# A change to a kernel

A Trainium2 kernel in Tile for eight cores. Each change is traced through the code before it is run; then its result is given, and at the end why.

## The inputs

From the reference program:

~~~python
kernel_name = 'mk_adj_preln_d2_adj_r2_860890'
~~~

The reference program's inputs, by name, type and shape, before any split over the cores:

~~~text
x: bfloat16 [2048, 256]
adj: bfloat16 [2048, 2048]
L0_gnn_W: bfloat16 [256, 256]
L0_gnn_attn_l: bfloat16 [256, 1]
L0_gnn_attn_r: bfloat16 [256, 1]
L1_gnn_W1: bfloat16 [256, 64]
L1_gnn_W2: bfloat16 [64, 64]
L1_gnn_W3: bfloat16 [256, 64]
L1_gnn_U1: bfloat16 [2, 256, 256]
L1_gnn_U2: bfloat16 [2, 256, 256]
L1_gnn_U3: bfloat16 [2, 256, 256]
L1_gnn_gamma: bfloat16 [256]
L1_gnn_beta: bfloat16 [256]
~~~

## The kernel

This version passes the check below. Lines that stand in the diff are not repeated here, as marked.

~~~python
import math
import numpy as np
import concourse.bass as bass
from concourse import mybir
from concourse.masks import make_identity
AF = mybir.ActivationFunctionType
OP = mybir.AluOpType
AX = mybir.AxisListType
# ... lines 9 to 16 stand in the diff
    return {"x": (eight, None), "adj": (eight, None)}
def kernel(tc, ins, outs):
    nc = tc.nc
    V, S, G, T = nc.vector, nc.scalar, nc.gpsimd, nc.tensor
    S.preload_act_table_set("natural_log_exp_and_others")
    with (
        tc.sbuf_pool(name="p", bufs=1) as p,
        tc.sbuf_pool(name="w2", bufs=2) as w2,
        tc.psum_pool(name="pb", bufs=3) as pb,
        tc.psum_pool(name="pa", bufs=2) as pa,
    ):
        def mk(shape, dt, name):
            return p.tile(shape, dt, name=name)
        def big(shape, dt=f32):
            return pb.tile(shape, dt, name="big")
        def sm(shape, dt=f32):
            return pa.tile(shape, dt, name="sm")
        as_, aall = mk([128, 4], f32, "as_"), mk([128, 8, 4], f32, "aall")
        hs, hall = mk([128, 2, W], bf, "hs"), mk([128, 8, 2, W], bf, "hall")
        xs, xall = mk([128, 2, W], bf, "xs"), mk([128, 8, 2, W], bf, "xall")
        xas, xaall = mk([128, 2, W], bf, "xas"), mk([128, 8, 2, W], bf, "xaall")
        ks = [mk([64, 256], bf, "ks%d" % s) for s in range(2)]
        kall = [mk([65, 8, 256], bf, "kall%d" % s) for s in range(2)]
        fbs, fball = mk([128, 2, 512], bf, "fbs"), mk([128, 8, 2, 512], bf, "fball")
        css, csall = mk([128, 16], f32, "css"), mk([128, 16], f32, "csall")
        os_, oall = mk([128, 2, 256], bf, "os_"), mk([128, 8, 2, 256], bf, "oall")
        shared = [t[:] for t in (aall, hall, xall, xaall, fball, csall)] + [k[0:64] for k in kall]
        with (
            tc.manual_schedule(engines={ET.PE, ET.DVE, ET.Activation}),
            tc.collective(replica_groups=[list(range(8))], shared_outs=shared, sems=8) as cc,
# ... lines 47 to 57 stand in the diff
            alr = mk([128, 2, 2], bf, "alr")
            W1, W3 = mk([128, 2, 64], bf, "W1"), mk([128, 2, 64], bf, "W3")
            Wm2 = mk([64, 64], bf, "Wm2")
            gam, bet = mk([128, 256], bf, "gam"), mk([128, 256], bf, "bet")
            U = [mk([128, 2, 2, 256], bf, "U%d" % k) for k in range(3)]
            ld = nc.sync.dma_start
            ld(out=x[:], in_=ins["x"].rearrange("(t p) d -> p t d", p=128))
            ld(out=Ws[:], in_=ins["L0_gnn_W"].rearrange("(b p) o -> p b o", p=128))
            for k, nm in enumerate(("L0_gnn_attn_l", "L0_gnn_attn_r")):
                ld(out=alr[:, :, k:k + 1], in_=ins[nm].rearrange("(b p) o -> p b o", p=128))
            for t in range(2):
                ld(out=adj[:, t, :], in_=ins["adj"][t * 128:(t + 1) * 128, :])
            ld(out=W1[:], in_=ins["L1_gnn_W1"].rearrange("(b p) o -> p b o", p=128))
            ld(out=Wm2[:], in_=ins["L1_gnn_W2"][:, :])
            ld(out=W3[:], in_=ins["L1_gnn_W3"].rearrange("(b p) o -> p b o", p=128))
            for k in range(3):
# ... lines 74 to 176 stand in the diff
            rj, F2 = mk([128, 16], f32, "rj"), mk([128, 16], f32, "F2")
# ... lines 178 to 189 stand in the diff
                t1 = w2.tile([128, 4, 256], bf, name="t1")
                for k in range(4):
# ... lines 192 to 243 stand in the diff
                    for b in range(2):
                        T.matmul(pk[:, k, 0:256], lhsT=w[:, b, :], rhs=xt[:, b, :], start=b == 0, stop=b == 1)
                    if k:
# ... lines 247 to 285 stand in the diff
                        j = 8 * c + k
                        T.matmul(ps[:, k, :], lhsT=kf[0:65, j * 128:(j + 1) * 128], rhs=q[0:65, t * 128:(t + 1) * 128], start=True, stop=True)
                    S.activation(eT[:, t, 8 * c:8 * c + 8, :], ps[:], AF.Exp)
                def total(t):
# ... lines 290 to 377 stand in the diff
            fbT = [mk([128, 4, 256], bf, "fbT%d" % s) for s in range(2)]
            cs = mk([128, 2], f32, "cs")
            st = {}
            def smoothing(s, src_all, own, width):
                def colsum():
                    V.tensor_reduce(cs[:], csall[:].rearrange("p (r f) -> p f r", r=8), AX.X, OP.add)
                if s == 0:
                    fill.append(colsum)
                for t in range(2):
                    def mm(j, t=t):
                        if j == 0:
                            st["ps"] = sm([128, width])
                        if j < 16:
                            T.matmul(st["ps"][:], lhsT=adjT[:, j, t * 128:(t + 1) * 128], rhs=src_all[:, j // 2, j % 2, 0:width], start=j == 0, stop=False)
                        else:
                            T.matmul(st["ps"][:], lhsT=idb[:], rhs=own[:, t, 0:width], start=False, stop=True)
                    for j in range(17):
                        fill.append(lambda j=j, mm=mm: mm(j))
                    def evac(t=t):
                        ps = st["ps"]
                        if s == 0:
                            V.tensor_scalar(rc[:, t, 0:1], ps[:, 256:257], 1e-12, None, OP.max)
                            V.tensor_scalar(rc[:, t, 1:2], cs[:, t:t + 1], 1.0, 1e-12, OP.add, OP.max)
                            V.reciprocal(rc[:, t, :], rc[:, t, :])
                    fill.append(evac)
                    for k in range(2):
                        def sc(t=t, k=k):
                            ps = st["ps"]
                            o = fbs if s == 0 else fb2
# ... lines 407 to 413 stand in the diff
                    def tr(t=t):
                        ps = sm([128, 4, 128], bf)
                        for b in range(4):
                            T.transpose(ps[:, b, :], o[:, t, b * 128:(b + 1) * 128], idb[:])
                        S.activation(fbT[s][:, :, t * 128:(t + 1) * 128], ps[:], AF.Copy)
                    fill.append(tr)
                    def zz(t=t):
                        ps = sm([128, 256])
                        for k in range(4):
# ... lines 423 to 475 stand in the diff
~~~

## The check

Each version is built for the chip and then run in the instruction-level simulator with its race detector on. The run must end, and the outputs must be finite and agree with the reference within bounds. A version can fail by a data race, a semaphore race, a deadlock, NaN or inf, wrong values, a read of memory that it has not written, or a refusal by the build. The simulator fills memory that was never written with NaN and refuses most reads of bytes that still belong to an earlier tile. Tile gives a tile its slot at its first write; tiles of one tag take their slots in the order in which the code first writes them, while other ready work may be reordered; a deadlock over slots is found when the kernel is built.

## Change 1, to the kernel above

~~~diff
--- before.py
+++ after.py
@@ -9,8 +9,8 @@
 ET = mybir.EngineType
 bf = mybir.dt.bfloat16
 f32 = mybir.dt.float32
-N_BIS = 9
-SPLIT = 9
+N_BIS = 8
+RANGE = math.log(20480.0)
 W = 258
 def input_shard_spec():
     eight = ("core_a", "core_b", "hbm")
@@ -47,11 +47,18 @@
         ):
             sems = list(cc.sems)
             def gather(dst, src):
+                waits.append(send(dst, src))
+                wait()
+            waits = []
+            def wait():
+                cc.wait_inc(*waits[0][:2], acquire=[waits[0][2]])
+                waits.pop(0)
+            def send(dst, src):
                 sem = sems.pop(0)
                 d = dst.rearrange("p r a b -> p r (a b)") if len(dst.shape) == 4 else dst
                 s = src.rearrange("p a b -> p (a b)") if len(src.shape) == 3 else src
                 n = cc.remote_dma_broadcast_einops(d, s, remote_sem=sem, repeat="R p f -> S p R f")
-                cc.wait_inc(sem, n, acquire=[dst])
+                return sem, n, dst
             x = mk([128, 2, 256], bf, "x")
             adj = mk([128, 2, 2048], bf, "adj")
             Ws = mk([128, 2, 256], bf, "Ws")
@@ -74,103 +81,115 @@
                 ld(out=U[k][:], in_=ins["L1_gnn_U%d" % (k + 1)].rearrange("s (b p) o -> p s b o", p=128))
             ld(out=gam[:], in_=ins["L1_gnn_gamma"][:].partition_broadcast(128))
             ld(out=bet[:], in_=ins["L1_gnn_beta"][:].partition_broadcast(128))
+            TT = range(2)
             idf = mk([128, 128], f32, "idf")
             idb = mk([128, 128], bf, "idb")
+            idh = mk([128, N_BIS, 128], bf, "idh")
             make_identity(nc, idf[:])
-            V.tensor_copy(idb[:], idf[:])
             one = mk([128, 1], bf, "one")
-            V.memset(one[:], 1.0)
+            neg = mk([128, 1], bf, "neg")
+            sg = mk([128, 4], bf, "sg")
             eps = mk([128, 1], f32, "eps")
-            V.memset(eps[:], 1e-5)
-            for t in range(2):
-                V.memset(hs[:, t, 256:258], 1.0)
-                V.memset(xs[:, t, 256:258], 1.0)
-                V.memset(xas[:, t, 256:258], 1.0)
-            V.memset(as_[:, 3:4], 0.0)
-            for k in kall:
-                G.memset(k[64:65], 1.0)
-            cm = mk([128, N_BIS], f32, "cm")
-            cp = mk([128, N_BIS], f32, "cp")
-            for n in range(1, N_BIS):
-                G.memset(cm[:, n - 1:n], 2.0 ** -(n + 1))
-                G.memset(cp[:, n - 1:n], -(2.0 ** -(n + 1)))
-            G.memset(cm[:, N_BIS - 1:N_BIS], 2.0 ** -N_BIS)
-            G.memset(cp[:, N_BIS - 1:N_BIS], 0.0)
+            mid = mk([128, 1], f32, "mid")
+            G.memset(one[:], 1.0)
+            G.memset(neg[:], -1.0)
+            G.memset(sg[:], 0.0)
+            kq_ = [mk([128, 4], f32, "kq%d" % k) for k in TT]
+            for k in kq_:
+                G.memset(k[:], 0.0)
+            G.memset(eps[:], 1e-5)
+            G.memset(mid[:], -0.5 * RANGE)
+            for b in (hs, xs, xas):
+                G.memset(b[:, :, 256:258], 1.0)
+            G.memset(as_[:, 3:4], 0.0)
             fill = []
             def slot(k):
                 for _ in range(k):
                     if fill:
                         fill.pop(0)()
             def flush():
-                while fill:
-                    fill.pop(0)()
-            def ln_rstd(mv, nm):
-                rs = mk(list(mv.shape[:-1]), f32, nm + "rs")
-                S.activation(rs[:], mv[..., 1], AF.Ln, bias=eps[:])
-                S.activation(rs[:], rs[:], AF.Exp, scale=-0.5)
-                return rs
+                slot(len(fill))
             mv0 = mk([128, 2, 2], f32, "mv0")
             st0 = mk([128, 2, 6], f32, "st0")
             tmp0 = mk([128, 2, 256], f32, "tmp0")
             h0 = mk([128, 2, 256], bf, "h0")
-            for t in range(2):
-                V.bn_stats(st0[:, t, :], x[:, t, :])
-                V.bn_aggr(mv0[:, t, :], st0[:, t, :])
-            rs0 = ln_rstd(mv0, "l0")
+            rs0 = mk([128, 2], f32, "rs0")
             WT = mk([128, 2, 256], bf, "WT")
-            ps = sm([128, 2, 2, 128], bf)
+            Wa = mk([128, 2, 2], bf, "Wa")
+            h0T = mk([128, 2, 256], bf, "h0T")
+            V.bn_stats(st0[:, 0, :], x[:, 0, :])
+            V.bn_stats(st0[:, 1, :], x[:, 1, :])
+            V.bn_aggr(mv0[:, 0, :], st0[:, 0, :])
+            V.bn_aggr(mv0[:, 1, :], st0[:, 1, :])
+            V.tensor_copy(idb[:], idf[:])
+            S.activation(rs0[:], mv0[:, :, 1], AF.Ln, bias=eps[:])
+            S.activation(rs0[:], rs0[:], AF.Exp, scale=-0.5)
+            psw = sm([128, 2, 2, 128], bf)
             for t in range(2):
                 for b in range(2):
-                    T.transpose(ps[:, b, t, :], Ws[:, t, b * 128:(b + 1) * 128], idb[:])
+                    T.transpose(psw[:, b, t, :], Ws[:, t, b * 128:(b + 1) * 128], idb[:])
+            S.activation(WT[:], psw[:].rearrange("p b t i -> p b (t i)"), AF.Copy)
             for t in range(2):
                 V.tensor_scalar(tmp0[:, t, :], x[:, t, :], mv0[:, t, 0:1], 0.0, OP.subtract, OP.max)
-            S.activation(WT[:], ps[:].rearrange("p b t i -> p b (t i)"), AF.Copy)
-            V.tensor_scalar(h0[:, 0, :], tmp0[:, 0, :], rs0[:, 0:1], None, OP.mult)
-            V.tensor_scalar(h0[:, 1, :], tmp0[:, 1, :], rs0[:, 1:2], None, OP.mult)
-            Wa = mk([128, 2, 2], bf, "Wa")
             pw = sm([128, 2, 2])
             for b in range(2):
                 for o in range(2):
                     T.matmul(pw[:, b, :], lhsT=WT[:, o, b * 128:(b + 1) * 128], rhs=alr[:, o, :], start=o == 0, stop=o == 1)
             S.activation(Wa[:], pw[:], AF.Copy)
-            h0T = mk([128, 2, 256], bf, "h0T")
-            ps = sm([128, 2, 2, 128], bf)
-            for t in range(2):
+            ph0 = sm([128, 2, 2, 128], bf)
+            for t in range(2):
+                V.tensor_scalar(h0[:, t, :], tmp0[:, t, :], rs0[:, t:t + 1], None, OP.mult)
                 for b in range(2):
-                    T.transpose(ps[:, b, t, :], h0[:, t, b * 128:(b + 1) * 128], idb[:])
-            V.tensor_copy(h0T[:], ps[:].rearrange("p b t i -> p b (t i)"))
+                    T.transpose(ph0[:, b, t, :], h0[:, t, b * 128:(b + 1) * 128], idb[:])
+            V.tensor_copy(h0T[:], ph0[:].rearrange("p b t i -> p b (t i)"))
             pab = big([128, 2, 512])
             pa2 = sm([128, 2])
+            ph = big([128, 2, 512])
+            for b in range(2):
+                T.matmul(pab[:, 1, 0:256], lhsT=Wa[:, b, 1:2].to_broadcast([128, 128]), rhs=h0T[:, b, :], start=b == 0, stop=b == 1)
             for t in range(2):
                 for b in range(2):
                     T.matmul(pa2[:, t:t + 1], lhsT=h0T[:, b, t * 128:(t + 1) * 128], rhs=Wa[:, b, 1:2], start=b == 0, stop=b == 1)
-            for k in (1, 0):
-                for b in range(2):
-                    T.matmul(pab[:, k, 0:256], lhsT=Wa[:, b, k:k + 1].to_broadcast([128, 128]), rhs=h0T[:, b, :], start=b == 0, stop=b == 1)
-            a1b = mk([128, 256], f32, "a1b")
+            V.tensor_reduce(as_[:, 2:3], pab[:, 1, 0:256], AX.X, OP.max)
             V.tensor_copy(as_[:, 0:2], pa2[:])
-            V.tensor_reduce(as_[:, 2:3], pab[:, 1, 0:256], AX.X, OP.max)
-            gather(aall[:], as_[:])
-            S.activation(a1b[:], pab[:, 0, 0:256], AF.Copy)
-            ph = big([128, 2, 512])
+            waits.append(send(aall[:], as_[:]))
             for t in range(2):
                 for b in range(2):
                     T.matmul(ph[:, t, 0:256], lhsT=h0T[:, b, t * 128:(t + 1) * 128], rhs=Ws[:, b, :], start=b == 0, stop=b == 1)
-                if t:
-                    S.activation(hs[:, t, 0:256], ph[:, t, 0:256], AF.Copy)
+            V.tensor_copy(hs[:, 0, 0:256], ph[:, 0, 0:256])
+            S.activation(hs[:, 1, 0:256], ph[:, 1, 0:256], AF.Copy)
+            waits.append(send(hall[:], hs[:]))
+            wait()
+            wait()
+            for b in range(2):
+                T.matmul(pab[:, 0, 0:256], lhsT=Wa[:, b, 0:1].to_broadcast([128, 128]), rhs=h0T[:, b, :], start=b == 0, stop=b == 1)
+            a1b = mk([128, 256], f32, "a1b")
+            S.activation(a1b[:], pab[:, 0, 0:256], AF.Copy)
+            adjT = mk([128, 16, 256], bf, "adjT")
+            psT = [None, None]
+            def adjtr(g, t):
+                if t == 0:
+                    psT[g] = big([128, 8, 256], bf)
+                for k in range(8):
+                    j = 8 * g + k
+                    T.transpose(psT[g][:, k, t * 128:(t + 1) * 128], adj[:, t, j * 128:(j + 1) * 128], idb[:])
+            adjtr(0, 0)
+            adjtr(0, 1)
+            adjtr(1, 0)
+            adjtr(1, 1)
+            def adjev(q, eng):
+                src = psT[q // 2][:, 4 * (q % 2):4 * (q % 2) + 4, :]
+                if eng is V:
+                    V.tensor_copy(adjT[:, 4 * q:4 * q + 4, :], src)
                 else:
-                    V.tensor_copy(hs[:, t, 0:256], ph[:, t, 0:256])
-            gather(hall[:], hs[:])
-            adjT = mk([128, 16, 256], bf, "adjT")
-            for g in range(2):
-                ps = big([128, 8, 256], bf)
-                for k in range(8):
-                    for t in range(2):
-                        j = 8 * g + k
-                        T.transpose(ps[:, k, t * 128:(t + 1) * 128], adj[:, t, j * 128:(j + 1) * 128], idb[:])
-                V.tensor_copy(adjT[:, 8 * g:8 * g + 4, :], ps[:, 0:4, :])
-                S.activation(adjT[:, 8 * g + 4:8 * g + 8, :], ps[:, 4:8, :], AF.Copy)
+                    S.activation(adjT[:, 4 * q:4 * q + 4, :], src, AF.Copy)
+            adjev(0, V)
             xm1 = mk([128, 2, 256], f32, "xm1")
+            G.tensor_scalar(xm1[:], x[:], 1.0, None, OP.subtract)
+            for n in range(N_BIS):
+                G.tensor_scalar(idh[:, n, :], idf[:], 2.0 ** -(n + 2), None, OP.mult)
+            for k in kall:
+                G.memset(k[64:65], 1.0)
             a2x = mk([128, 1], f32, "a2x")
             bj = mk([128, 8, 2], f32, "bj")
             sp = mk([128, 256], f32, "sp")
@@ -178,12 +197,31 @@
             E2 = mk([128, 256], bf, "E2")
             V.tensor_reduce(a2x[:], aall[:, :, 2], AX.X, OP.max)
             V.tensor_scalar(sp[:], a1b[:], a2x[:], 0.0, OP.add, OP.max)
+            V.tensor_scalar(bj[:], aall[:, :, 0:2], a2x[:], None, OP.subtract)
             S.activation(E2[:], sp[:], AF.Exp, scale=-0.8)
-            V.tensor_scalar(bj[:], aall[:, :, 0:2], a2x[:], None, OP.subtract)
             bjf = bj[:].rearrange("p a b -> p (a b)")
             S.activation(rj[:], bjf, AF.Exp, scale=0.8)
             S.activation(F2[:], bjf, AF.Exp, scale=0.2)
-            V.tensor_scalar(xm1[:], x[:], 1.0, None, OP.subtract)
+            for q in range(1, 4):
+                adjev(q, S)
+            W1T = mk([64, 2, 128], bf, "W1T")
+            W12 = mk([128, 2, 64], bf, "W12")
+            psq = sm([64, 2, 128], bf)
+            for b in range(2):
+                T.transpose(psq[:, b, :], W1[:, b, :], idb[:])
+            S.activation(W1T[:], psq[:], AF.Copy)
+            pcs = big([128, 16])
+            for j in range(16):
+                for t in range(2):
+                    T.matmul(pcs[:, j:j + 1], lhsT=adj[:, t, j * 128:(j + 1) * 128], rhs=one[:], start=t == 0, stop=t == 1)
+            S.activation(css[:], pcs[:], AF.Copy)
+            pwq = big([128, 2, 64])
+            for b in range(2):
+                T.matmul(pwq[:, b, :], lhsT=W1T[:, b, :], rhs=Wm2[:], start=True, stop=True)
+            S.activation(W12[:], pwq[:], AF.Copy)
+            sem = sems.pop(0)
+            n = cc.remote_dma_broadcast_einops(csall[:], css[:], remote_sem=sem, rearrange="R p (S f) -> S p (R f)")
+            cc.wait_inc(sem, n, acquire=[csall[:]])
             po = [sm([128, 257]) for t in range(2)]
             t4 = mk([128, 16, 256], bf, "t4")
             for g in range(4):
@@ -192,52 +230,47 @@
                     j = 4 * g + k
                     V.tensor_scalar(t1[:, k, :], E2[:], rj[:, j:j + 1], F2[:, j:j + 1], OP.max, OP.mult)
                 V.tensor_tensor(t4[:, 4 * g:4 * g + 4, :], t1[:], adjT[:, 4 * g:4 * g + 4, :], OP.mult)
-            for t in range(2):
-                for j in range(16):
-                    T.matmul(po[t][:], lhsT=t4[:, j, t * 128:(t + 1) * 128], rhs=hall[:, j // 2, j % 2, 0:257], start=j == 0, stop=j == 15)
-            W1T = mk([64, 2, 128], bf, "W1T")
-            W12 = mk([128, 2, 64], bf, "W12")
-            ps = big([64, 2, 128], bf)
-            for b in range(2):
-                T.transpose(ps[:, b, :], W1[:, b, :], idb[:])
-            V.tensor_copy(W1T[:], ps[:])
-            pw = big([128, 2, 64])
-            for b in range(2):
-                T.matmul(pw[:, b, :], lhsT=W1T[:, b, :], rhs=Wm2[:], start=True, stop=True)
-            V.tensor_copy(W12[:], pw[:])
-            pcs = big([128, 16])
-            for j in range(16):
-                for t in range(2):
-                    T.matmul(pcs[:, j:j + 1], lhsT=adj[:, t, j * 128:(j + 1) * 128], rhs=one[:], start=t == 0, stop=t == 1)
+                for j in range(4 * g, 4 * g + 4):
+                    for t in range(2):
+                        T.matmul(po[t][:], lhsT=t4[:, j, t * 128:(t + 1) * 128], rhs=hall[:, j // 2, j % 2, 0:257], start=j == 0, stop=j == 15)
             x1 = mk([128, 2, 256], f32, "x1")
             rd = mk([128, 2], f32, "rd")
             mv1 = mk([128, 2, 2], f32, "mv1")
             st1 = mk([128, 2, 6], f32, "st1")
-            nmr = mk([128, 2], f32, "nmr")
             rs1 = mk([128, 2], f32, "rs1")
             xT = mk([128, 2, 256], bf, "xT")
+            ez = mk([128, 2, 256], f32, "ez")
+            rl = mk([128, 2, 256], f32, "rl")
             qT = [mk([65, 256], bf, "qT%d" % s) for s in range(2)]
-            for t in range(2):
+            for t in TT:
                 V.tensor_scalar(rd[:, t:t + 1], po[t][:, 256:257], 1e-9, None, OP.add)
-                V.reciprocal(rd[:, t:t + 1], rd[:, t:t + 1])
-                ez = w2.tile([128, 256], f32, name="ez")
-                rl = w2.tile([128, 256], f32, name="rl")
-                S.activation(ez[:], po[t][:, 0:256], AF.Exp, scale=rd[:, t:t + 1])
-                S.activation(rl[:], po[t][:, 0:256], AF.Relu, scale=rd[:, t:t + 1])
-                V.scalar_tensor_tensor(ez[:], ez[:], 1.0, xm1[:, t, :], OP.min, OP.add)
-                V.tensor_tensor(x1[:, t, :], ez[:], rl[:], OP.add)
+            V.reciprocal(rd[:], rd[:])
+            for t in TT:
+                S.activation(ez[:, t, :], po[t][:, 0:256], AF.Exp, scale=rd[:, t:t + 1])
+            V.scalar_tensor_tensor(rl[:, 1, :], po[1][:, 0:256], rd[:, 1:2], xm1[:, 1, :], OP.mult, OP.add)
+            S.activation(rl[:, 0, :], po[0][:, 0:256], AF.Relu, scale=rd[:, 0:1])
+            V.scalar_tensor_tensor(ez[:, 0, :], ez[:, 0, :], 1.0, xm1[:, 0, :], OP.min, OP.add)
+            V.tensor_tensor(rl[:, 1, :], rl[:, 1, :], xm1[:, 1, :], OP.max)
+            V.tensor_tensor(x1[:, 0, :], ez[:, 0, :], rl[:, 0, :], OP.add)
+            V.scalar_tensor_tensor(x1[:, 1, :], ez[:, 1, :], 1.0, rl[:, 1, :], OP.min, OP.add)
+            for t in TT:
                 V.bn_stats(st1[:, t, :], x1[:, t, :])
+            for t in TT:
                 V.bn_aggr(mv1[:, t, :], st1[:, t, :])
                 S.activation(rs1[:, t:t + 1], mv1[:, t, 1:2], AF.Ln, bias=eps[:])
                 S.activation(rs1[:, t:t + 1], rs1[:, t:t + 1], AF.Exp, scale=-0.5)
-            for t in range(2):
-                tmp = w2.tile([128, 256], f32, name="ez")
-                V.tensor_scalar(tmp[:], x1[:, t, :], mv1[:, t, 0:1], 0.0, OP.subtract, OP.max)
-                V.tensor_scalar(xs[:, t, 0:256], tmp[:], rs1[:, t:t + 1], None, OP.mult)
+            for t in TT:
+                V.tensor_scalar(ez[:, t, :], x1[:, t, :], mv1[:, t, 0:1], 0.0, OP.subtract, OP.max)
+            for t in TT:
+                V.tensor_scalar(xs[:, t, 0:256], ez[:, t, :], rs1[:, t:t + 1], None, OP.mult)
+            def xtr(src, dst, t):
                 ps = sm([128, 2, 128], bf)
                 for b in range(2):
-                    T.transpose(ps[:, b, :], xs[:, t, b * 128:(b + 1) * 128], idb[:])
-                S.activation(xT[:, :, t * 128:(t + 1) * 128], ps[:], AF.Copy)
+                    T.transpose(ps[:, b, :], src[:, t, b * 128:(b + 1) * 128], idb[:])
+                if t:
+                    V.tensor_copy(dst[:, :, t * 128:(t + 1) * 128], ps[:])
+                else:
+                    S.activation(dst[:, :, t * 128:(t + 1) * 128], ps[:], AF.Copy)
             def kq(s, xt):
                 pk = big([64, 2, 512])
                 for k, w in enumerate((W3, W12)):
@@ -247,39 +280,36 @@
                         S.activation(qT[s][0:64], pk[:, k, 0:256], AF.Copy)
                     else:
                         V.tensor_copy(ks[s][:], pk[:, k, 0:256])
+            for t in TT:
+                xtr(xs, xT, t)
             kq(0, xT)
-            gather(kall[0][0:64], ks[0][:])
-            gather(xall[:], xs[:])
+            waits.append(send(kall[0][0:64], ks[0][:]))
+            waits.append(send(xall[:], xs[:]))
+            wait()
+            wait()
             x1b = mk([128, 2, 256], f32, "x1b")
-            V.tensor_tensor(x1b[:], x1[:], bet[:, None, :].to_broadcast([128, 2, 256]), OP.add)
-            V.tensor_copy(css[:], pcs[:])
-            sem = sems.pop(0)
-            n = cc.remote_dma_broadcast_einops(csall[:], css[:], remote_sem=sem, rearrange="R p (S f) -> S p (R f)")
-            cc.wait_inc(sem, n, acquire=[csall[:]])
-            def attend(s, xx, dst):
+            G.tensor_tensor(x1b[:], x1[:], bet[:, None, :].to_broadcast([128, 2, 256]), OP.add)
+            eT = mk([128, 2, 16, 128], bf, "eT")
+            def attend(s, xx, finish):
                 nm = "a%d" % s
                 q = qT[s]
                 kf = kall[s][:].rearrange("p r i -> p (r i)")
-                m = mk([128, 2], f32, nm + "m")
                 nmx = mk([128, 2], bf, nm + "nmx")
                 mx = mk([128, 2, 2], f32, nm + "mx")
-                eT = mk([128, 2, 16, 128], bf, "eT")
-                c9 = mk([128, 2], f32, nm + "c9")
-                lr = mk([128, 2], f32, nm + "lr")
-                th = [mk([128, 1], f32, nm + "th%d" % t) for t in range(2)]
-                wm = mk([128, 2, N_BIS], f32, nm + "wm")
-                wd = mk([128, 2, N_BIS], f32, nm + "wd")
-                def rowmax(t, c):
+                nc9 = mk([128, 2], f32, nm + "nc9")
+                F = mk([128, 4], f32, nm + "F")
+                def row(t, c):
                     ps = big([128, 1024])
                     for h in range(2):
                         T.matmul(ps[:, h * 512:(h + 1) * 512], lhsT=q[0:64, t * 128:(t + 1) * 128], rhs=kf[0:64, c * 1024 + h * 512:c * 1024 + (h + 1) * 512], start=True, stop=True)
+                    return ps
+                def rowmax(t, c, ps):
                     V.tensor_reduce(mx[:, t, c:c + 1], ps[:], AX.X, OP.max)
-                def maxrow(t):
-                    V.tensor_tensor(m[:, t:t + 1], mx[:, t, 0:1], mx[:, t, 1:2], OP.max)
-                    V.tensor_scalar(nmx[:, t:t + 1], m[:, t:t + 1], -1.0, None, OP.mult)
+                def negmax(t):
+                    V.tensor_scalar(nmx[:, t:t + 1], mx[:, t, 0:1], mx[:, t, 1:2], -1.0, OP.max, OP.mult)
                     ps = sm([128, 128])
                     T.matmul(ps[:], lhsT=nmx[:, t:t + 1].to_broadcast([128, 128]), rhs=idb[:], start=True, stop=True)
-                    S.activation(q[64:65, t * 128:(t + 1) * 128], ps[64:65, :], AF.Copy)
+                    return ps
                 def expT(t, c):
                     ps = big([128, 8, 128])
                     for k in range(8):
@@ -290,88 +320,114 @@
                     ps = sm([128, 1])
                     for j in range(16):
                         T.matmul(ps[:], lhsT=eT[:, t, j, :], rhs=one[:], start=j == 0, stop=j == 15)
-                    S.activation(lr[:, t:t + 1], ps[:], AF.Ln, scale=0.1 / 2048)
-                    tb1 = w2.tile([128, 1], bf, name="tb1_%d" % t)
-                    S.activation(tb1[:], lr[:, t:t + 1], AF.Exp, scale=0.5)
-                    V.tensor_scalar(c9[:, t:t + 1], ps[:], 0.9, None, OP.mult)
-                    return tb1
-                def tables(t):
-                    S.activation(th[t][:], lr[:, t:t + 1], AF.Exp, scale=0.5)
-                    S.activation(wm[:, t, :], cm[:], AF.Exp, scale=lr[:, t:t + 1])
-                    S.activation(wd[:, t, :], cp[:], AF.Exp, scale=lr[:, t:t + 1])
-                    V.tensor_tensor(wd[:, t, :], wd[:, t, :], wm[:, t, :], OP.subtract)
-                dg = [None, None]
-                mask = [None, None]
-                tbs = [None, None]
-                def bcast(t, tb1):
-                    T.matmul(dg[t][:, 1, 0:128], lhsT=tb1[:].to_broadcast([128, 128]), rhs=idb[:], start=True, stop=True)
-                    tbs[t] = w2.tile([128, 128], bf, name="tb%d" % t)
-                    S.activation(tbs[t][:], dg[t][:, 1, 0:128], AF.Copy)
-                def half(t, h, final=False):
-                    j0, j1 = ((0, SPLIT), (SPLIT, 16))[h]
-                    if h == 0:
-                        mask[t] = w2.tile([128, 16, 128], bf, name="mask%d" % t)
-                    V.tensor_tensor(mask[t][:, j0:j1, :], eT[:, t, j0:j1, :], tbs[t][:, None, :].to_broadcast([128, j1 - j0, 128]), OP.is_ge)
-                    if not final:
-                        for j in range(j0, j1):
-                            T.matmul(dg[t][:, 0, 0:128], lhsT=eT[:, t, j, :], rhs=mask[t][:, j, :], start=j == 0, stop=j == 15)
-                def update(t, n):
-                    junk = w2.tile([128, 128], f32, name="junk")
-                    F = w2.tile([128, 1], f32, name="F%d" % t)
-                    v = w2.tile([128, 1], f32, name="v%d" % t)
-                    tb1 = w2.tile([128, 1], bf, name="tb1_%d" % t)
-                    V.tensor_tensor_reduce(junk[:], dg[t][:, 0, 0:128], idf[:], 1.0, 0.0, OP.mult, OP.add, F[:])
-                    V.tensor_scalar(v[:], F[:], c9[:, t:t + 1], wd[:, t, n - 1:n], OP.is_ge, OP.mult)
-                    V.scalar_tensor_tensor(tb1[:], v[:], wm[:, t, n - 1:n], th[t][:], OP.add, OP.mult)
+                    S.activation(nc9[:, t:t + 1], ps[:], AF.Copy, scale=-0.9)
+                ps00, ps01, ps10, ps11 = row(0, 0), row(0, 1), row(1, 0), row(1, 1)
+                rowmax(0, 0, ps00)
+                rowmax(0, 1, ps01)
+                pn = negmax(0)
+                S.activation(q[64:65, 0:128], pn[64:65, :], AF.Copy)
+                expT(0, 0)
+                rowmax(1, 0, ps10)
+                expT(0, 1)
+                rowmax(1, 1, ps11)
+                pn = negmax(1)
+                slot(FILL0)
+                mk1 = [w2.tile([128, 16, 128], bf, name="mf%d" % t) for t in TT]
+                def uni(t, c):
+                    V.tensor_scalar(mk1[t][:, 8 * c:8 * c + 8, :], eT[:, t, 8 * c:8 * c + 8, :], math.exp(-0.5 * RANGE), None, OP.is_ge)
+                dg = [None]
+                def sl(h):
+                    return slice(64 * h, 64 * h + 64)
+                def fmm(t, h, m, j0, j1):
+                    for j in range(j0, j1):
+                        T.matmul(dg[0][sl(h), t, 0:64], lhsT=eT[:, t, j, sl(h)], rhs=m[:, j, :], start=j == 0, stop=j == 15)
+                def uf(t, c):
+                    for h in TT:
+                        fmm(t, h, mk1[t][:, :, sl(h)], 8 * c, 8 * c + 8)
+                uni(0, 0)
+                V.tensor_copy(q[64:65, 128:256], pn[64:65, :])
+                uni(0, 1)
+                expT(1, 0)
+                expT(1, 1)
+                dg[0] = big([128, 2, 512])
+                for h in TT:
+                    fmm(0, h, mk1[0][:, :, sl(h)], 0, 16)
+                total(0)
+                kb = [big([128, 2, 512]) for t in TT]
+                tbs = [None] * 4
+                def upd(i, n):
+                    t, h = i // 2, i % 2
+                    junk = w2.tile([128, 64], f32, name="junk")
+                    V.tensor_tensor_reduce(junk[sl(h)], dg[0][sl(h), t, 0:64], idf[sl(h), sl(h)], 1.0, 0.0, OP.mult, OP.add, F[sl(h), i:i + 1])
+                    ident = idh[:, n - 1, sl(h)]
+                    S.activation(sg[sl(h), i:i + 1], F[sl(h), i:i + 1], AF.Sign, bias=nc9[sl(h), t:t + 1])
+                    T.matmul(kb[t][:, h, 0:64], lhsT=sg[:, i:i + 1].to_broadcast([128, 128]), rhs=ident, start=n == 1, stop=True)
                     if n < N_BIS:
-                        V.scalar_tensor_tensor(th[t][:], v[:], wm[:, t, n - 1:n], th[t][:], OP.add, OP.mult)
-                    bcast(t, tb1)
-                def apply(t):
-                    me = w2.tile([128, 16, 128], bf, name="me%d" % t)
-                    ps = sm([128, 257])
-                    for h in range(2):
-                        half(t, h, final=True)
-                        j0, j1 = ((0, SPLIT), (SPLIT, 16))[h]
-                        V.tensor_tensor(me[:, j0:j1, :], mask[t][:, j0:j1, :], eT[:, t, j0:j1, :], OP.mult)
-                        for j in range(j0, j1):
-                            T.matmul(ps[:], lhsT=me[:, j, :], rhs=xx[:, j // 2, j % 2, 0:257], start=j == 0, stop=j == 15)
-                    rr = w2.tile([128, 1], f32, name="rr%d" % t)
-                    V.reciprocal(rr[:], ps[:, 256:257])
-                    S.activation(dst[:, t, 0:256], ps[:, 0:256], AF.Copy, scale=rr[:])
-                rowmax(0, 0)
-                rowmax(0, 1)
-                rowmax(1, 0)
-                maxrow(0)
-                expT(0, 0)
-                rowmax(1, 1)
-                expT(0, 1)
-                maxrow(1)
-                expT(1, 0)
-                tb = total(0)
-                dg[0] = big([128, 2, 512])
-                bcast(0, tb)
-                expT(1, 1)
-                tables(0)
-                half(0, 0)
-                tb = total(1)
-                dg[1] = big([128, 2, 512])
-                bcast(1, tb)
-                tables(1)
-                for n in range(1, N_BIS + 1):
-                    if n > 1:
-                        half(0, 0)
-                        update(1, n - 1)
-                    half(0, 1)
+                        tbs[i] = w2.tile([128, 64], bf, name="tb%d" % i)
+                        o = tbs[i][:]
+                    else:
+                        if h == 0:
+                            tbs[t] = w2.tile([128, 128], bf, name="tbf%d" % t)
+                        o = tbs[t][:, sl(h)]
+                    S.activation(o, kb[t][:, h, 0:64], AF.Exp, scale=RANGE, bias=mid[:])
+                    if n < N_BIS:
+                        k = kq_[n % 2]
+                        S.activation(k[sl(h), i:i + 1], sg[sl(h), i:i + 1], AF.Identity, scale=2.0 ** -(n + 1), bias=kq_[1 - n % 2][sl(h), i:i + 1] if n > 1 else 0.0)
+                def mask(i, n):
+                    t, h = i // 2, i % 2
+                    m = w2.tile([128, 16, 64], bf, name="m%d" % i)
+                    V.tensor_tensor(m[:], eT[:, t, :, sl(h)], tbs[i][:, None, :].to_broadcast([128, 16, 64]), OP.is_ge)
+                    fmm(t, h, m, 0, 16)
+                    lk = kq_[(n - 1) % 2][:, i:i + 1].bitcast(bf)[:, 1:2]
+                    T.matmul(kb[t][:, h, 0:64], lhsT=lk.to_broadcast([128, 128]), rhs=idb[:, sl(h)], start=True, stop=False)
+                    if n == N_BIS:
+                        T.matmul(kb[t][:, h, 0:64], lhsT=neg[:].to_broadcast([128, 128]), rhs=idh[:, n - 1, sl(h)], start=False, stop=False)
+                uni(1, 0)
+                upd(0, 1)
+                upd(1, 1)
+                uni(1, 1)
+                for h in TT:
+                    fmm(1, h, mk1[1][:, :, sl(h)], 0, 16)
+                total(1)
+                for n in range(2, N_BIS + 1):
+                    mask(0, n)
+                    if n == 2:
+                        upd(2, 1)
+                    upd(3, n - 1)
                     slot(FILL)
-                    half(1, 0)
-                    update(0, n)
-                    half(1, 1)
+                    mask(1, n)
+                    upd(0, n)
                     slot(FILL)
-                apply(0)
-                update(1, N_BIS)
-                apply(1)
-            FILL = 4
-            xa2 = mk([128, 2, 256], bf, "xa2")
+                    mask(2, n)
+                    upd(1, n)
+                    slot(FILL)
+                    mask(3, n)
+                    upd(2, n)
+                    slot(FILL)
+                flush()
+                ap = [None, None]
+                fm = [w2.tile([128, 16, 128], bf, name="mf%d" % t) for t in TT]
+                me = [w2.tile([128, 16, 128], bf, name="me%d" % t) for t in TT]
+                def fmask(t, c):
+                    j = slice(8 * c, 8 * c + 8)
+                    V.tensor_tensor(fm[t][:, j, :], eT[:, t, j, :], tbs[t][:, None, :].to_broadcast([128, 8, 128]), OP.is_ge)
+                def fmul(t, c):
+                    j = slice(8 * c, 8 * c + 8)
+                    V.tensor_tensor(me[t][:, j, :], fm[t][:, j, :], eT[:, t, j, :], OP.mult)
+                    if c == 0:
+                        ap[t] = sm([128, 257])
+                    for j in range(8 * c, 8 * c + 8):
+                        T.matmul(ap[t][:], lhsT=me[t][:, j, :], rhs=xx[:, j // 2, j % 2, 0:257], start=j == 0, stop=j == 15)
+                fmask(0, 0)
+                upd(3, N_BIS)
+                fmul(0, 0)
+                fmask(0, 1)
+                fmul(0, 1)
+                fmask(1, 0)
+                fmul(1, 0)
+                fmask(1, 1)
+                fmul(1, 1)
+                finish(ap)
             rc = mk([128, 2, 2], f32, "rc")
             ZA = mk([128, 2, 256], f32, "ZA")
             fb2 = mk([128, 2, 512], bf, "fb2")
@@ -407,7 +463,7 @@
                             S.activation(o[:, t, k * 256:(k + 1) * 256], ps[:, k * 256:(k + 1) * 256] if s else ps[:, 0:256], AF.Copy, scale=rc[:, t, k:k + 1])
                         fill.append(sc)
                 if s == 0:
-                    fill.append(lambda: gather(fball[:], fbs[:]))
+                    fill.append(lambda: waits.append(send(fball[:], fbs[:])))
             def zpart(s, base):
                 o = fbs if s == 0 else fb2
                 for t in range(2):
@@ -423,53 +479,57 @@
                             T.matmul(ps[:], lhsT=fbT[s][:, k, t * 128:(t + 1) * 128], rhs=U[k // 2][:, s, k % 2, :], start=k == 0, stop=k == 3)
                         V.tensor_tensor(ZA[:, t, :], ps[:], base[:, t, 0:256], OP.add)
                     fill.append(zz)
+            def finish0(ap):
+                rr = mk([128, 2], f32, "rr0")
+                for t in TT:
+                    V.reciprocal(rr[:, t:t + 1], ap[t][:, 256:257])
+                    S.activation(xas[:, t, 0:256], ap[t][:, 0:256], AF.Copy, scale=rr[:, t:t + 1])
+            FILL, FILL0 = 1, 12
             smoothing(0, xall, xs, 257)
             zpart(0, xs)
-            attend(0, xall, xas)
-            flush()
+            attend(0, xall, finish0)
             xaT = mk([128, 2, 256], bf, "xaT")
-            def xtr(src, dst):
-                for t in range(2):
-                    ps = sm([128, 2, 128], bf)
+            for t in TT:
+                xtr(xas, xaT, t)
+            kq(1, xaT)
+            waits.insert(0, send(kall[1][0:64], ks[1][:]))
+            zx = []
+            for t in TT:
+                pz = big([128, 2, 512])
+                for k in (1, 0):
                     for b in range(2):
-                        T.transpose(ps[:, b, :], src[:, t, b * 128:(b + 1) * 128], idb[:])
-                    if t:
-                        S.activation(dst[:, :, t * 128:(t + 1) * 128], ps[:], AF.Copy)
-                    else:
-                        V.tensor_copy(dst[:, :, t * 128:(t + 1) * 128], ps[:])
-            xtr(xas, xaT)
-            kq(1, xaT)
-            gather(kall[1][0:64], ks[1][:])
-            gather(xaall[:], xas[:])
-            def zxa(t, s, xt):
-                ps = sm([128, 256])
-                for b in range(2):
-                    T.matmul(ps[:], lhsT=xt[:, b, t * 128:(t + 1) * 128], rhs=U[2][:, s, b, :], start=b == 0, stop=b == 1)
-                V.tensor_tensor(ZA[:, t, :], ps[:], ZA[:, t, :], OP.add)
+                        T.matmul(pz[:, k, 0:256], lhsT=xaT[:, b, t * 128:(t + 1) * 128], rhs=U[2][:, k, b, :], start=b == 0, stop=b == 1)
+                S.activation(xas[:, t, 0:256], pz[:, 1, 0:256], AF.Copy)
+                zx.append(pz)
+            waits.append(send(xaall[:], xas[:]))
+            wait()
+            wait()
+            wait()
+            for t in TT:
+                V.tensor_tensor(ZA[:, t, :], zx[t][:, 0, 0:256], ZA[:, t, :], OP.add)
             smoothing(1, fball, fbs, 512)
             zpart(1, ZA)
-            for t in range(2):
-                fill.append(lambda t=t: zxa(t, 0, xaT))
-            slot(8)
-            attend(1, xaall, xa2)
-            flush()
-            xa2T = mk([128, 2, 256], bf, "xa2T")
-            xtr(xa2, xa2T)
-            mv = mk([128, 2, 2], f32, "mv2")
-            stt = mk([128, 2, 6], f32, "st2")
-            for t in range(2):
-                zxa(t, 1, xa2T)
-                V.bn_stats(stt[:, t, :], ZA[:, t, :])
-                V.bn_aggr(mv[:, t, :], stt[:, t, :])
-            rs = ln_rstd(mv, "l2")
-            for t in range(2):
-                y = w2.tile([128, 256], f32, name="ez")
-                V.tensor_scalar(y[:], ZA[:, t, :], mv[:, t, 0:1], rs[:, t:t + 1], OP.subtract, OP.mult)
-                V.tensor_tensor(y[:], y[:], gam[:], OP.mult)
-                V.tensor_tensor(os_[:, t, :], y[:], x1b[:, t, :], OP.add)
-        with tc.collective(replica_groups=[list(range(8))], shared_outs=[oall[:]], sems=1, stream="out") as cc:
-            n = cc.remote_dma_broadcast_einops(oall[:].rearrange("p r a b -> p r (a b)"), os_[:].rearrange("p a b -> p (a b)"), remote_sem=cc.sems[0], repeat="R p f -> S p R f")
-            cc.wait_inc(cc.sems[0], n, acquire=[oall[:]])
+            def finish1(ap):
+                rr = mk([128, 2], f32, "rr1")
+                mv = mk([128, 2, 2], f32, "mv2")
+                stt = mk([128, 2, 6], f32, "st2")
+                rs = mk([128, 2], f32, "rs2")
+                for t in TT:
+                    V.reciprocal(rr[:, t:t + 1], ap[t][:, 256:257])
+                    V.scalar_tensor_tensor(ZA[:, t, :], ap[t][:, 0:256], rr[:, t:t + 1], ZA[:, t, :], OP.mult, OP.add)
+                    V.bn_stats(stt[:, t, :], ZA[:, t, :])
+                    V.bn_aggr(mv[:, t, :], stt[:, t, :])
+                    S.activation(rs[:, t:t + 1], mv[:, t, 1:2], AF.Ln, bias=eps[:])
+                    S.activation(rs[:, t:t + 1], rs[:, t:t + 1], AF.Exp, scale=-0.5)
+                for t in TT:
+                    V.tensor_scalar(ez[:, t, :], ZA[:, t, :], mv[:, t, 0:1], rs[:, t:t + 1], OP.subtract, OP.mult)
+                    V.tensor_tensor(ez[:, t, :], ez[:, t, :], gam[:], OP.mult)
+                    V.tensor_tensor(os_[:, t, :], ez[:, t, :], x1b[:, t, :], OP.add)
+            attend(1, xaall, finish1)
+        with tc.collective(replica_groups=[list(range(8))], shared_outs=[oall[:, :, 0], oall[:, :, 1]], sems=2, stream="out") as cc:
+            for t in range(2):
+                n = cc.remote_dma_broadcast_einops(oall[:, :, t], os_[:, t], remote_sem=cc.sems[t], repeat="R p f -> S p R f")
+                cc.wait_inc(cc.sems[t], n, acquire=[oall[:, :, t]])
         ov = outs[0].rearrange("(r t p) d -> p r t d", p=128, t=2)
-        for hlf, eng in enumerate((nc.sync, nc.scalar)):
-            eng.dma_start(out=ov[:, hlf * 4:hlf * 4 + 4], in_=oall[:, hlf * 4:hlf * 4 + 4])
+        for t, eng in enumerate((nc.sync, nc.scalar)):
+            eng.dma_start(out=ov[:, :, t], in_=oall[:, :, t])
~~~

### Trace

**Step 1. The hunks.**
- Constants: `N_BIS` goes from 9 to 8, and `RANGE = log(20480)` replaces `SPLIT`.
- `gather` splits into `send` and `wait` over the list `waits`; this touches the eight semaphores.
- Prologue: memsets move to G. New are `idh`, `neg`, `sg`, `mid` and `kq_`, and the transposes and sends are reordered (tags `sm`, `big`).
- Adjacency: `adjtr`/`adjev` through `psT`, with W12 and column sums moved earlier.
- ELU and norm: `ez` and `rl` move to pool `p`.
- `attend`: four `row` tiles, half-tile bisection `upd`/`mask`, one `dg` and two `kb` tiles, tags `mf`, `m0`–`m3`, `tb`, `tbf`.
- Tail: `finish0`/`finish1`, U3 applied before the exchange, two output broadcasts.

**Step 2. Semaphores and waits.** Does each wait meet its own send? `sems=8`. The pops are aall, hall, csall, kall0, xall, fball, kall1 and xaall, which is eight. The list is empty after the first two `wait()` pairs. The fill item then appends fball, `waits.insert(0, ...)` puts kall1 in front, and xaall is appended; three `wait()` calls drain it. Each semaphore has one broadcast and one wait. `colsum` reads csall after its own `cc.wait_inc`. fball is first read in `attend(1)`, after the three waits.

**Step 3. Are sources rewritten in flight?** xas is filled by `finish0`, transposed by `xtr`, overwritten from `pz[:, 1]`, and only then sent. fbs is left alone afterwards because s=1 writes `fb2`. Columns 256:258 come from `G.memset(b[:, :, 256:258], 1.0)`. Each destination is filled once. Nothing opens here.

**Step 4. PSUM slots, prologue.** A `big` is 4 KiB (two banks, three slots) and an `sm` is one bank (two slots): eight banks. `psT[0]` follows pab and ph. `psT[1]` and pcs take the slots of ph and pab, whose last readers, both hs copies and `S.activation(a1b...)`, are emitted before them; pwq follows `adjev(1, S)`. For `sm`, ph0 follows the WT copy, pa2 follows Wa, psq follows h0T, and `po` takes pa2's and psq's slots after their readers. No cycle.

**Step 5. Four row tiles on three slots.** Can `ps11` hang? PE writes ps00, ps01 and ps10, then ps11 waits for ps00. Its reader `rowmax(0, 0, ps00)` is later in the text but on DVE, and nothing ahead of it there needs ps11. `pk` also frees through the qT and ks copies. expT(0,0) takes ps01's slot after `rowmax(0, 1)`, and expT(0,1) takes ps10's after `rowmax(1, 0)`. DVE meets these in that order, so PE merely stalls.

**Step 6. The other slots in attend.** pn(0) frees through the q copy. pn(1) stays until `V.tensor_copy(q[64:65, 128:256], pn[64:65, :])`, while twelve fill items open `st["ps"]` in pn(0)'s slot. total(0) then takes pn(1)'s, freed by that copy, which precedes it. dg and two kb fill all three `big` slots; the fill uses only `sm`. Fill is 46 items in call 0: 12 + 28 popped, six flushed before `ap` takes both `sm` slots. Call 1 has 44, four flushed. Afterwards pk, pz0 and pz1 take three slots, read before the next ps01 and ps10.

**Step 7. Bisection by hand.** `uni` tests exp(-RANGE/2). upd(i,1) gives kb = ±2^-2, since `idh[:, 0]` is 2^-2, and Exp with bias mid gives exp(RANGE(kb - 0.5)). kq_[1] = sg/4. At n=2, mask reads kq_[1] as `lk` with start=True, and upd adds ±2^-3 with start=False. At n=5, mask reads kq_[0]. At n=8, mask reads kq_[1], adds -2^-9 through `neg`, and upd adds ±2^-9: the accepted lower end. All-minus ends at -0.5, threshold 1/20480; no range is lost.

Is the bf16 upper half of kq_ exact? Through n=7 it is a multiple of 2^-8 below one half, at most seven significant bits, so for signs of ±1 the dropped half is zero.

**Step 8. Accumulation bits.** The PSUM page of the Trainium skill says a starting matmul clears a whole bank over the quadrants it writes. kb[t][:, h] puts each i in its own bank, so the open group from mask to upd is undisturbed. dg[sl(h), t] uses bank t with quadrants 0–1 or 2–3. Each 16-matmul group completes before another opens there, and the F read precedes the next overwrite in program order.

**Step 9. Unwritten rows.** The kb matmul reads all 128 rows of sg column i, but upd writes only `sl(h)`. `G.memset(sg[:], 0.0)` and the kq_ memsets supply the rest, and later writes stay inside the same rows. F, nc9 and junk are read only where written. kall row 64 gets 1.0 from the moved G.memset before expT.

**Step 10. The reuse of `tbs`.** At n=8, upd(0,8) replaces tbs[0] after mask(0,8). upd(2,8) replaces tbs[1] with tbf1 after mask(1,8). mask(2,8) and mask(3,8) read tbs[2] and tbs[3], untouched. `fmask(1, 0)` follows `upd(3, N_BIS)`, which fills the second half of tbf1.

**Step 11. Operands.** dg at partitions 64–127 pairs with `idf[sl(h), sl(h)]` in the same quadrant. M=64 at start 64 is a legal column tile. G touches only SBUF. `scalar_tensor_tensor` calls on `po` and `ap` have one PSUM tensor each. Sign is a cheap function; the ScalarE page says such fillers sit in every set, and the back end places loads in any case.

**Step 12. Space.** w2 is t1 4 KiB, mf, me and m 16 KiB each, plus about 2.5 KiB. The listed `p` tiles come to about 140 KiB. The sum near 195 KiB is under the roughly 208 KiB usable.

**Step 13. Algebra and accuracy.** rl[:,1] is max(z + xm1, xm1), which is relu(z) + xm1, so x1 is unchanged. Applying U3 before averaging commutes, and the ones column is untouched. Bracket width is 9.93/256, about 4 % in threshold, coarser than before. It admits only entries just under the cut, so the shift should be small; the bound is not printed.

**Step 14. Output.** oall[:, :, t] and os_[:, t] match `R p f -> S p R f`, each half has its own semaphore, and the DMAs read by t.

**Step 15. Weighing.** No fault was found. The riskiest new access is the full-column read of sg and kq_, closed by the zero memsets; the fourth row tile is closed by rowmax(0,0) on DVE. What remains is the coarser cut and unseen builder rules on the bitcast. The forecast is a pass.

Verdict before the run: it passes the check (chance of passing: 77 in 100).

### Result

The version passed the check.

## Why change 1 passed

A near version deadlocked:

~~~text
concourse.bass_interp.DeadlockException: Deadlock detected!
Tile sm_2462 (needed by I-2463, InstMatmult from kernel.py::463) is waiting for a slot of tag 'sm' (without tag= or offset=, a tile's tag is its name) of pool 'pa' (bufs=2); all of that tag's slots are held by sm_2422, sm_2443.
If the tiles on a line above must be live at the same time, raise bufs= for their tag or give some of them another tag.
Core 0, ins I-2464, InstMatmult from kernel.py::463 deadlocked waiting for instruction I-2463, InstMatmult from kernel.py::463 to start in instruction I-2464
[cut]
~~~

From that version to this one (the hunks that bear on the fault; 8 others are left out):

~~~diff
--- before.py
+++ after.py
@@ -396,4 +405,5 @@
                     upd(2, n)
                     slot(FILL)
+                flush()
                 ap = [None, None]
                 fm = [w2.tile([128, 16, 128], bf, name="mf%d" % t) for t in TT]
@@ -495,5 +505,5 @@
             wait()
             wait()
-            flush()
+            wait()
             for t in TT:
                 V.tensor_tensor(ZA[:, t, :], zx[t][:, 0, 0:256], ZA[:, t, :], OP.add)
@@ -501,5 +511,4 @@
             zpart(1, ZA)
             def finish1(ap):
-                flush()
                 rr = mk([128, 2], f32, "rr1")
                 mv = mk([128, 2, 2], f32, "mv2")
~~~

The easiest place to break is pool `pa`, with two slots for tag `sm`. `ap[0]` and `ap[1]` fill both, and queued fill items still need `sm` tiles. The added `flush()` ahead of `ap = [None, None]` drains them first.

For the second call, the near version flushed only at the top of `finish1`, after both `ap` tiles were written. There the queue has 44 items and 40 are popped, so the first left is `tr`, which opens `sm`. Its transpose needs a slot. Each `ap` frees only after the `scalar_tensor_tensor` that adds it to `ZA`, emitted behind the flush, and that reads the `ZA` written by `zz`, itself after `tr`. This is a cycle.

The ids fit. From `ap[0]` to `ap[1]` come 16 matmuls, two masks and two multiplies, which matches sm_2422 to sm_2443. After `ap[1]` come 16 matmuls, one mask and one multiply, ending at 2461, just before sm_2462. The message gives ids and not variables, but its line agrees: the hunk headers on both sides of line 463 put it ten lines lower in this version, at 473, which is the `T.transpose` of `tr`.

In the first call six items remained, among them the last `sc`, still reading a smoothing tile; the near version flushed them only after its `wait()` lines. The new `flush()` covers that as well. The deciding rule, that a tile waits until one of its tag's `bufs` slots is free, comes from the message.

On a chip. No chip run of this version is shown, and a pass in the simulator leaves that open.

The trace in hindsight. The forecast was right. Step 6 decided it: "six flushed before `ap` takes both `sm` slots" and "Call 1 has 44, four flushed". Recounted, the first call has 1 + 40 + 1 + 4 = 46 items and the second 40 + 4 = 44; 12 + 28 = 40 are popped in each. Step 15 ranked other accesses as riskiest, though the order of `flush()` and `ap` carried the larger risk. The result settles its doubts about the bitcast and the coarser cut, for the check only. Step 13 rested on an unprinted bound.

To carry over. When deferred work that opens tiles of a tag is queued beside long-lived tiles of the same tag, count the items still queued when those tiles take the last slots, and check that the drain comes before their first write.
